# A change to a kernel

A Trainium2 kernel in Tile for eight cores. Each change is traced through the code before it is run; then its result is given, and at the end why.

## The inputs

From the reference program:

~~~python
kernel_name = 'mk_conv_seq_d1_conv_nhwc256_f00ea6'
~~~

The reference program's inputs, by name, type and shape, before any split over the cores:

~~~text
x: bfloat16 [16, 64, 64, 256]
L0_conv_qkv_w: bfloat16 [256, 768]
L0_conv_qkv_b: bfloat16 [768]
L0_conv_proj_w: bfloat16 [256, 256]
L0_conv_proj_b: bfloat16 [256]
L0_conv_n1_w: bfloat16 [256]
L0_conv_n1_b: bfloat16 [256]
L0_conv_n2_w: bfloat16 [256]
L0_conv_n2_b: bfloat16 [256]
L0_conv_mlp_w1: bfloat16 [256, 512]
L0_conv_mlp_b1: bfloat16 [512]
L0_conv_mlp_w2: bfloat16 [512, 256]
L0_conv_mlp_b2: bfloat16 [256]
~~~

## The kernel

This version passes the check below.

~~~python
import numpy as np
import concourse.bass as bass
import concourse.tile as tile
from concourse import mybir
from concourse.libnrt import ArmIdentity
from concourse.kernels.custom_comms.operand import get_peer_info
BF = mybir.dt.bfloat16
F32 = mybir.dt.float32
U16 = mybir.dt.uint16
ACT = mybir.ActivationFunctionType
ALU = mybir.AluOpType
POOL = mybir.EngineType.Pool
SP = mybir.EngineType.SP
NARM = 512
Q0 = [0, 9, 18, 27, 36, 45, 54]
QN = [9, 9, 9, 9, 9, 9, 10]
K0 = [0, 8, 17, 26, 35, 44, 53]
GROUPS = [[0, 1, 2, 3], [4, 5, 6]]
STYPE = [0, 1, 1, 1, 1, 1, 2]
SCALE = 32 ** -0.5
BIG = -30000.0
def input_shard_spec():
    return {"x": (("core_a", "core_b", "hbm"), None, None, None)}
def _rel(s, i):
    return min(max(i - 1, 0), 61) - K0[s]
def _mask_tables():
    left = np.zeros((128, 128), np.float32)
    for r in range(9):
        for a in range(11):
            for b in range(11):
                if not (r <= a <= r + 2):
                    left[r, a * 11 + b] = BIG
                if not (r <= b <= r + 2):
                    left[9 + r, a * 11 + b] = BIG
    offs = {}
    cols = []
    o = 0
    for ty, s in ((0, 0), (1, 1), (2, 6)):
        for gi, g in enumerate(GROUPS):
            offs[(ty, gi)] = o
            for blk in g:
                for i in range(Q0[s], Q0[s] + QN[s]):
                    for j in range(Q0[blk], Q0[blk] + QN[blk]):
                        v = np.zeros(32, np.float32)
                        v[_rel(s, i)] = 1.0
                        v[9 + _rel(blk, j)] = 1.0
                        cols.append(v)
                        o += 1
    right = np.stack(cols, axis=1)
    l4 = np.zeros((128, 128), np.float32)
    r4 = np.zeros((128, o), np.float32)
    for g in range(4):
        l4[32 * g:32 * g + 32] = left[:32]
        r4[32 * g:32 * g + 32] = right
    return l4, r4, offs, o
def kernel(tc, ins, outs):
    nc = tc.nc
    I = {k.replace("L0_conv_", ""): v for k, v in ins.items()}
    x2d = I["x"].rearrange("b h w c -> (b h w) c")
    out2d = outs[0].rearrange("b h w c -> (b h w) c")
    l4, r4, moffs, mtot = _mask_tables()
    l4_d = nc.inline_tensor(l4, name="mask_left")
    r4_d = nc.inline_tensor(r4, name="mask_right")
    eye_d = nc.inline_tensor(np.eye(128, dtype=np.float32), name="eye128")
    log2pa = {}
    for k in range(NARM):
        a = ArmIdentity(k, n=NARM)
        log2pa[(a.node_id_4, a.logical)] = a.pa
    from contextlib import ExitStack
    es = ExitStack()
    with es:
        sb = lambda name, bufs: es.enter_context(tc.sbuf_pool(name=name, bufs=bufs))
        es.enter_context(tc.manual_schedule(engines={mybir.EngineType.Activation}))
        cp = sb("const", 1)
        xp = sb("xp", 16)
        hp = sb("hp", 3)
        h2p = sb("h2p", 4)
        qkp = sb("qkp", 2)
        wp_ = sb("wp_", 1)
        vp = sb("vp", 2)
        pp = sb("pp", 2)
        rp = sb("rp", 2)
        tp = sb("tp", 2)
        gp = sb("gp", 4)
        op = sb("op", 2)
        sp = sb("sp", 2)
        psS = es.enter_context(tc.psum_pool(name="psS", bufs=1))
        psO = es.enter_context(tc.psum_pool(name="psO", bufs=1))
        psW = es.enter_context(tc.psum_pool(name="psW", bufs=2))
        xT = [[xp.tile([128, 2, 512], BF, name=f"xT{i}_{j}", tag="xT") for j in range(8)] for i in range(2)]
        def load(img):
            for j in range(8):
                nc.sync.dma_start_transpose(xT[img][j][:], x2d[img * 4096 + j * 512: img * 4096 + (j + 1) * 512, :])
        def const(shape, dt, name):
            return cp.tile(shape, dt, name=name)
        wqkv_raw = gp.tile([128, 2, 768], BF, name="wqkv_raw", tag="G")
        w1_raw = gp.tile([128, 2, 512], BF, name="w1_raw", tag="G")
        wqkv = const([128, 2, 768], BF, "wqkv")
        wp = const([128, 2, 256], BF, "wp")
        w1 = const([128, 2, 512], BF, "w1")
        w2 = const([128, 4, 256], BF, "w2")
        vecs = const([128, 18], BF, "vecs")
        vecf = const([128, 18], F32, "vecf")
        b1c = const([128, 4], BF, "b1c")
        b2b = const([128, 2, 256], BF, "b2b")
        ident = const([128, 128], BF, "ident")
        ml = const([128, 128], BF, "ml")
        mr = const([128, mtot], BF, "mr")
        ones = const([128, 32], BF, "ones")
        qkb = const([128, 2], F32, "qkb")
        pbe = const([128, 2], F32, "pbe")
        b1e = const([128, 4], F32, "b1e")
        vbb = const([128, 2], BF, "vbb")
        SET = "natural_log_exp_and_others"
        load(0)
        nc.scalar.preload_act_table_set(SET)
        with nc.allow_non_contiguous_dma("small vectors"):
            nc.scalar.dma_start(wqkv_raw[:], I["qkv_w"].rearrange("(k p) m -> p k m", p=128))
            for nm, c, n in (("n1_w", 0, 2), ("n1_b", 2, 2), ("n2_w", 4, 2), ("n2_b", 6, 2), ("qkv_b", 8, 6), ("proj_b", 14, 2)):
                nc.scalar.dma_start(vecs[:, c:c + n], I[nm].rearrange("(m p) -> p m", p=128))
            nc.gpsimd.dma_start(ml[:], l4_d[:])
            nc.gpsimd.dma_start(mr[:], r4_d[:])
            nc.gpsimd.dma_start(ident[:], eye_d[:])
            nc.sync.dma_start(wp[:], I["proj_w"].rearrange("(k p) m -> p k m", p=128))
            nc.sync.dma_start(w1_raw[:], I["mlp_w1"].rearrange("(k p) m -> p k m", p=128))
            nc.sync.dma_start(w2[:], I["mlp_w2"].rearrange("(k p) m -> p k m", p=128))
            nc.sync.dma_start(b1c[:], I["mlp_b1"].rearrange("(m p) -> p m", p=128))
            for t in range(2):
                nc.sync.dma_start(b2b[:, t, :], I["mlp_b2"][:].partition_broadcast(128))
        load(1)
        nc.vector.memset(ones[:], 1.0)
        nc.vector.tensor_copy(vecf[:, 0:16], vecs[:, 0:16])
        for k in range(2):
            nc.vector.tensor_scalar(wqkv[:, k, :], wqkv_raw[:, k, :], vecf[:, k:k + 1], None, op0=ALU.mult)
        def fold_bias(dst, w, m, src, add):
            pb = psW.tile([128, 512], F32, name="pw", tag="w")
            for k in range(2):
                nc.tensor.matmul(pb[:, 0:1], w[:, k, m * 128:(m + 1) * 128], src[k], start=(k == 0), stop=(k == 1))
            nc.vector.tensor_tensor(dst, pb[:, 0:1], add, op=ALU.add)
        def fold1():
            n1b = [vecs[:, 2 + k:3 + k] for k in range(2)]
            for m in range(2):
                fold_bias(qkb[:, m:m + 1], wqkv_raw, m, n1b, vecf[:, 8 + m:9 + m])
            for m in range(2):
                fold_bias(vbb[:, m:m + 1], wqkv_raw, 4 + m, n1b, vecf[:, 12 + m:13 + m])
        def fold2():
            for k in range(2):
                nc.vector.tensor_scalar(w1[:, k, :], w1_raw[:, k, :], vecf[:, 4 + k:5 + k], None, op0=ALU.mult)
            for m in range(2):
                fold_bias(pbe[:, m:m + 1], wp, m, [vbb[:, k:k + 1] for k in range(2)], vecf[:, 14 + m:15 + m])
            for m in range(4):
                fold_bias(b1e[:, m:m + 1], w1_raw, m, [vecs[:, 6 + k:7 + k] for k in range(2)], b1c[:, m:m + 1])
        class Asinh:
            def __init__(self, dst, src, before=None):
                self.dst, self.src, self.before = dst, src, before
            def prep(self):
                if self.before:
                    self.before()
                self.u = tp.tile([128, 2, 512], F32, name="u", tag="u")
                nc.gpsimd.tensor_tensor(self.u[:], self.src[:], self.src[:], op=ALU.mult)
            def p1(self):
                u, x = self.u, self.src
                nc.scalar.activation(u[:], u[:], ACT.Ln, bias=1.0)
                nc.scalar.activation(u[:], u[:], ACT.Exp, scale=0.5)
                sg = tp.tile([128, 2, 512], BF, name="sg", tag="sg")
                nc.vector.tensor_scalar(sg[:].bitcast(U16), x[:].bitcast(U16), 0x7FFF, None, op0=ALU.bitwise_and)
                nc.vector.tensor_tensor(u[:], sg[:], u[:], op=ALU.add)
            def p2(self):
                u, x = self.u, self.src
                sg = tp.tile([128, 2, 512], BF, name="sg", tag="sg")
                d = self.dst
                L = tp.tile([128, 2, 512], BF, name="L", tag="L")
                nc.scalar.activation(L[:], u[:], ACT.Ln)
                nc.vector.tensor_scalar(sg[:].bitcast(U16), x[:].bitcast(U16), 0x8000, 0x3F80, op0=ALU.bitwise_and, op1=ALU.bitwise_or)
                v = lambda t: t[:].rearrange("p k (r c) -> p k r c", c=64)
                nc.gpsimd.tensor_tensor(d, v(L), v(sg), op=ALU.mult)
        big = lambda nm: hp.tile([128, 64, 2, 64], BF, name=nm, tag="h")
        h1 = [None, None]
        A = [None, None]
        H2 = {}
        G = {}
        def a1(img, j):
            return Asinh(h1[img][:, 8 * j:8 * j + 8].rearrange("p r k c -> p k r c"), xT[img][j])
        def proj(img, j):
            for m in range(2):
                ps = psW.tile([128, 512], F32, name="pw", tag="w")
                for hh in range(2):
                    nc.tensor.matmul(ps[:].rearrange("p (r c) -> p r c", c=64), wp[:, hh, m * 128:(m + 1) * 128],
                                     A[img][:, 8 * j:8 * j + 8, hh, :], start=(hh == 0), stop=(hh == 1))
                xt = xT[img][j]
                nc.vector.scalar_tensor_tensor(xt[:, m, :], ps[:], pbe[:, m:m + 1], xt[:, m, :], op0=ALU.add, op1=ALU.add)
        def a2(img, j):
            H2[img, j] = h = h2p.tile([128, 2, 512], BF, name=f"h2_{img}_{j}", tag="h2")
            return Asinh(h[:].rearrange("p k (r c) -> p k r c", c=64), xT[img][j], before=lambda: proj(img, j))
        def qkv(img, s):
            hv = h1[img]
            Kt = qkp.tile([128, 2, 7, 121], BF, name="Kt", tag="K")
            Qt = qkp.tile([128, 2, 640], BF, name="Qt", tag="Q")
            Vt = vp.tile([128, 7, 256], BF, name="Vt", tag="V")
            Wt = wp_.tile([128, 2, 7, 121], BF, name="Wt", tag="W")
            work = []
            def window(b):
                nc.gpsimd.tensor_copy(Wt[:, :, b, :].rearrange("p k (r c) -> p k r c", c=11),
                                      hv[:, K0[s]:K0[s] + 11, :, K0[b]:K0[b] + 11].rearrange("p r k c -> p k r c"))
            def kproj(hh, b0, nb):
                ps = psW.tile([128, 512], F32, name="pw", tag="w")
                for k in range(2):
                    nc.tensor.matmul(ps[:, :nb * 121], wqkv[:, k, (2 + hh) * 128:(3 + hh) * 128],
                                     Wt[:, k, b0:b0 + nb, :].rearrange("p b t -> p (b t)"), start=(k == 0), stop=(k == 1))
                nc.vector.tensor_copy(Kt[:, hh, b0:b0 + nb, :].rearrange("p b t -> p (b t)"), ps[:, :nb * 121])
            def qproj(hh, r0, nr):
                ps = psW.tile([128, 512], F32, name="pw", tag="w")
                for k in range(2):
                    nc.tensor.matmul(ps[:, :nr * 64].rearrange("p (r c) -> p r c", c=64), wqkv[:, k, hh * 128:(hh + 1) * 128],
                                     hv[:, Q0[s] + r0:Q0[s] + r0 + nr, k, :], start=(k == 0), stop=(k == 1))
                nc.vector.tensor_scalar(Qt[:, hh, r0 * 64:(r0 + nr) * 64], ps[:, :nr * 64], qkb[:, hh:hh + 1], None, op0=ALU.add)
            def vproj(b0, nb):
                ps = psW.tile([128, 512], F32, name="pw", tag="w")
                for b in range(nb):
                    for k in range(2):
                        nc.tensor.matmul(ps[:121, b * 256:(b + 1) * 256], Wt[:, k, b0 + b, :], wqkv[:, k, 512:768], start=(k == 0), stop=(k == 1))
                nc.vector.tensor_copy(Vt[:121, b0:b0 + nb, :], ps[:121, :nb * 256].rearrange("p (b c) -> p b c", b=nb))
            def w4():
                for b in range(7):
                    window(b)
            n2 = QN[s] - 5
            work = [w4,
                    lambda: (qproj(0, 0, 5), qproj(0, 5, n2)),
                    lambda: (kproj(0, 0, 4), kproj(0, 4, 3)),
                    lambda: (vproj(0, 2), vproj(2, 2)),
                    lambda: (vproj(4, 2), vproj(6, 1)),
                    lambda: (qproj(1, 0, 5), qproj(1, 5, n2)),
                    lambda: (kproj(1, 0, 4), kproj(1, 4, 3))]
            return (Qt, Kt, Vt), work
        class HG:
            def __init__(self, img, s, gi, hh, QKV):
                self.img, self.s, self.gi, self.hh = img, s, gi, hh
                self.Qt, self.Kt, self.Vt = QKV
                self.grp = GROUPS[gi]
                self.nr = QN[s]
                self.offs = {}
                o = 0
                for b in self.grp:
                    self.offs[b] = o
                    o += self.nr * QN[b]
                self.n = o
            def scores(self):
                n, nr, hh, offs = self.n, self.nr, self.hh, self.offs
                mo = moffs[(STYPE[self.s], self.gi)]
                Qv = self.Qt[:].rearrange("p h (r c) -> p h r c", c=64)
                self.S = S = psS.tile([128, 4, 512], F32, name="S", tag="S")
                for g in range(4):
                    nc.tensor.matmul(S[:121, g, :n], ml[32 * g:32 * g + 18, :121], mr[32 * g:32 * g + 18, mo:mo + n],
                                     start=True, stop=False, tile_position=(32 * g, 0))
                for b in self.grp:
                    w = QN[b]
                    for g in range(4):
                        nc.tensor.matmul(S[:121, g, offs[b]:offs[b] + nr * w],
                                         self.Kt[32 * g:32 * g + 32, hh, b, :],
                                         Qv[32 * g:32 * g + 32, hh, 0:nr, Q0[b]:Q0[b] + w],
                                         start=False, stop=(b == self.grp[-1]), tile_position=(32 * g, 0))
            def exp(self):
                n = self.n
                self.P = P = pp.tile([128, 4, 360], BF, name="P", tag="P")
                nc.scalar.activation(P[:121, :, :n], self.S[:121, :, :n], ACT.Exp, scale=SCALE)
            def pv(self):
                n, nr, hh, offs, P = self.n, self.nr, self.hh, self.offs, self.P
                self.O = O = psO.tile([128, 512], F32, name="O", tag="O")
                self.D = D = psO.tile([128, 512], F32, name="D", tag="D")
                for g in range(4):
                    nc.tensor.matmul(D[32 * g:32 * g + 32, :n], ones[:121, :32], P[:121, g, :n],
                                     start=True, stop=True, tile_position=(0, 32 * g))
                for b in self.grp:
                    w = QN[b]
                    for g in range(4):
                        nc.tensor.matmul(O[32 * g:32 * g + 32, offs[b]:offs[b] + nr * w],
                                         self.Vt[:121, b, hh * 128 + 32 * g:hh * 128 + 32 * g + 32],
                                         P[:121, g, offs[b]:offs[b] + nr * w],
                                         start=True, stop=True, tile_position=(0, 32 * g))
            def norm(self):
                n, nr, hh, s, O = self.n, self.nr, self.hh, self.s, self.O
                r = rp.tile([128, 360], F32, name="r", tag="r")
                nc.scalar.activation(r[:, :n], self.D[:, :n], ACT.Ln)
                nc.scalar.activation(r[:, :n], r[:, :n], ACT.Exp, scale=-1.0)
                rows = A[self.img][:, Q0[s]:Q0[s] + nr, hh]
                runs = [(0, 4)] if self.gi == 0 else [(4, 2), (6, 1)]
                for b0, nb in runs:
                    w, lo = QN[b0], self.offs[b0]
                    hi = lo + nb * nr * w
                    src = lambda t: t[:, lo:hi].rearrange("p (b r c) -> p b r c", b=nb, c=w)
                    nc.vector.tensor_tensor(rows[:, :, Q0[b0]:Q0[b0] + nb * w].rearrange("p r (b c) -> p b r c", c=w),
                                            src(O), src(r), op=ALU.mult)
        def mlp1(img, j):
            g = gp.tile([128, 4, 512], BF, name="G", tag="G")
            S = psS.tile([128, 4, 512], F32, name="S", tag="S")
            h2 = H2[img, j]
            for m in range(4):
                for k in range(2):
                    nc.tensor.matmul(S[:, m, :], w1[:, k, m * 128:(m + 1) * 128], h2[:, k, :], start=(k == 0), stop=(k == 1))
                nc.scalar.activation(g[:, m, :], S[:, m, :], ACT.Gelu, bias=b1e[:, m:m + 1])
            G[img, j] = g
        def gelu_batch(img, js):
            nc.scalar.preload_act_table_set("gelu_and_others")
            for j in js:
                mlp1(img, j)
            nc.scalar.preload_act_table_set(SET)
        def mlp2(img, j, i):
            g, xt = G[img, j], xT[img][j]
            ps = psW.tile([128, 512], F32, name="pw", tag="w")
            for t in range(2):
                for k in range(4):
                    nc.tensor.matmul(ps[:, t * 256:(t + 1) * 256], g[:, k, i * 256 + t:i * 256 + 256:2], w2[:, k, :], start=(k == 0), stop=False)
                for c in range(2):
                    nc.tensor.matmul(ps[:, t * 256 + c * 128:t * 256 + (c + 1) * 128],
                                     xt[:, c, i * 256 + t:i * 256 + 256:2], ident[:], start=False, stop=(c == 1))
            ot = op.tile([128, 512], BF, name="ot", tag="ot")
            nc.vector.tensor_tensor(ot[:], ps[:], b2b[:].rearrange("p t c -> p (t c)"), op=ALU.add)
            send(img, j * 512 + i * 256, ot)
        def send(img, tok, ot):
            st = sp.tile([128, 7, 512], BF, name="st", tag="st")
            dst = lambda q: out2d[(q * 2 + img) * 4096 + tok:(q * 2 + img) * 4096 + tok + 256, :].rearrange("(p t) c -> p (t c)", t=2)
            with tc.collective(replica_groups=[list(range(8))], shared_outs=[st[:]], sems=1, alternate_barrier_sems=True) as cc:
                sem = cc.sems[0]
                for arm in tc.SwitchCoreId([POOL, SP], n=NARM):
                    r = arm.logical % 8
                    base = arm.logical - r
                    root = log2pa[(arm.node_id_4, base)]
                    if r != 0:
                        pi = get_peer_info(arm.pa, root)
                        cc.remote_dma(st[:, r - 1, :], ot[:], remote_sem=sem, pid=pi.peer_pid,
                                      routing_id=pi.peer_routing_id, dma_engine_mask=pi.peer_dma_mask)
                    else:
                        tot = sum(bin(get_peer_info(log2pa[(arm.node_id_4, base + q)], arm.pa).peer_dma_mask).count("1") for q in range(1, 8))
                        cc.wait_entry_barrier(synchronizes=[st[:]])
                        cc.wait_inc(sem, tot, acquire=[st[:]])
                        nc.sync.dma_start(dst(0), ot[:])
                        for q in range(1, 8):
                            nc.sync.dma_start(dst(q), st[:, q - 1, :])
        class Fill:
            def __init__(self, units):
                self.todo = [*units]
                self.half = False
                self.ready = False
            def step(self):
                if not self.todo:
                    return
                unit = self.todo[0]
                if not self.half:
                    if not self.ready:
                        unit.prep()
                    unit.p1()
                    self.half = True
                    self.ready = False
                    if len(self.todo) > 1:
                        self.todo[1].prep()
                        self.ready = True
                else:
                    unit.p2()
                    self.half = False
                    self.todo.pop(0)
            def add(self, units):
                first = not self.todo
                self.todo += units
                if self.todo and not self.ready and not (self.half and len(self.todo) < 2):
                    self.todo[1 if self.half else 0].prep()
                    self.ready = True
            def drain(self, n=99):
                while self.todo and n:
                    self.step()
                    n -= 1
        fill = Fill([])
        h1[0] = big("h1_0")
        fill.add([a1(0, 0), a1(0, 1), a1(0, 2)])
        fill.drain(1)
        fold1()
        fill.drain()
        A[0] = big("A0")
        h1[1] = big("h1_1")
        units = {}
        for s in range(5):
            units[s] = [(a1, 0, s + 3)]
            units[7 + s] = [(a1, 1, s + 3)]
        units[5] = [(a1, 1, 0), (a1, 1, 1)]
        units[6] = [(a1, 1, 2)]
        units[7] += [(a2, 0, 0)]
        units[8] += [(a2, 0, 1), (a2, 0, 2)]
        units[9] += [(a2, 0, 3)]
        units[10] += [(a2, 0, 4)]
        units[11] += [(a2, 0, 5), (a2, 0, 6)]
        units[12] = [(a2, 0, 7)]
        units[13] = []
        gelu_after = {9: (0, range(0, 4)), 12: (0, range(4, 8))}
        pieces = {10: [(0, 0, 0), (0, 0, 1), (0, 1, 0)], 11: [(0, 1, 1), (0, 2, 0), (0, 2, 1)],
                  12: [(0, 3, 0), (0, 3, 1)], 13: [(0, 4, 0), (0, 4, 1), (0, 5, 0), (0, 5, 1)]}
        nxt, work = qkv(0, 0)
        for w in work:
            w()
        hgs = []
        prev = None
        cur = [HG(0, 0, gi, hh, nxt) for hh in range(2) for gi in range(2)]
        cur[0].scores()
        for g in range(14):
            img, s = divmod(g, 7)
            if g == 7:
                A[1] = big("A1")
                fold2()
            if g + 1 < 14:
                nxt, work = qkv(*divmod(g + 1, 7))
                work[0]()
                work = work[1:]
                after = [HG(*divmod(g + 1, 7), gi, hh, nxt) for hh in range(2) for gi in range(2)]
            else:
                work, after = [], []
            fill.add([f(a, b) for f, a, b in units[g]])
            steps = 2 * len(units[g])
            pcs = [*pieces.get(g, [])]
            wq = [*work]
            for i in range(4):
                hg = cur[i]
                hg.exp()
                if i < 3:
                    cur[i + 1].scores()
                elif after:
                    while wq:
                        wq.pop(0)()
                    if g not in gelu_after:
                        after[0].scores()
                if prev:
                    prev.norm()
                hg.pv()
                prev = hg
                for _ in range(2):
                    if wq and i < 3:
                        wq.pop(0)()
                if pcs:
                    mlp2(*pcs.pop(0))
                k = (steps * (i + 1)) // 4 - (steps * i) // 4
                fill.drain(k)
            cur = after
            if g in gelu_after:
                im, js = gelu_after[g]
                gelu_batch(im, js)
                after[0].scores()
        prev.norm()
        mlp2(0, 6, 0)
        mlp2(0, 6, 1)
        mlp2(0, 7, 0)
        mlp2(0, 7, 1)
        last = None
        for js in (range(0, 2), range(2, 5), range(5, 8)):
            fill.add([a2(1, j) for j in js])
            fill.drain()
            gelu_batch(1, js)
            for j in js:
                mlp2(1, j, 0)
                mlp2(1, j, 1)
~~~

## The check

Each version is built for the chip and then run in the instruction-level simulator with its race detector on. The run must end, and the outputs must be finite and agree with the reference within bounds. A version can fail by a data race, a semaphore race, a deadlock, NaN or inf, wrong values, a read of memory that it has not written, or a refusal by the build. The simulator fills memory that was never written with NaN and refuses most reads of bytes that still belong to an earlier tile. Tile gives a tile its slot at its first write; tiles of one tag take their slots in the order in which the code first writes them, while other ready work may be reordered; a deadlock over slots is found when the kernel is built. The race detector takes semaphore waits and drains, with what follows from them, as order. Queue order serves between TensorE's matmuls and transposes, except in the row-tile case below; on another engine it does not order a compute instruction's write after an earlier compute instruction's read, whatever the distance. It also counts as data races, when nothing orders them, two engines on one PSUM bank and 32-partition quadrant, reads included; two matmuls from different row tiles of one tiling mode into one bank and quadrant; and two Pool instructions in which different Q7 cores both read or both write the same 16 partitions, the cores being counted from each operand's start partition. A wait on an engine's compute instruction covers its earlier compute instructions. Most reads of SBUF or PSUM bytes last written under another tensor's name are refused, padding included.

## Change 1, to the kernel above

~~~diff
--- before.py
+++ after.py
@@ -70,13 +70,13 @@
     es = ExitStack()
     with es:
         sb = lambda name, bufs: es.enter_context(tc.sbuf_pool(name=name, bufs=bufs))
-        es.enter_context(tc.manual_schedule(engines={mybir.EngineType.Activation}))
+        es.enter_context(tc.manual_schedule(engines={mybir.EngineType.Activation, mybir.EngineType.PE}))
         cp = sb("const", 1)
         xp = sb("xp", 16)
         hp = sb("hp", 3)
         h2p = sb("h2p", 4)
         qkp = sb("qkp", 2)
-        wp_ = sb("wp_", 1)
+        wp_ = sb("wp_", 2)
         vp = sb("vp", 2)
         pp = sb("pp", 2)
         rp = sb("rp", 2)
@@ -87,6 +87,7 @@
         psS = es.enter_context(tc.psum_pool(name="psS", bufs=1))
         psO = es.enter_context(tc.psum_pool(name="psO", bufs=1))
         psW = es.enter_context(tc.psum_pool(name="psW", bufs=2))
+        S = psS.tile([128, 4, 512], F32, name="S", tag="S")
         xT = [[xp.tile([128, 2, 512], BF, name=f"xT{i}_{j}", tag="xT") for j in range(8)] for i in range(2)]
         def load(img):
             for j in range(8):
@@ -112,14 +113,24 @@
         b1e = const([128, 4], F32, "b1e")
         vbb = const([128, 2], BF, "vbb")
         SET = "natural_log_exp_and_others"
-        load(0)
+        def load(img, js):
+            for j in js:
+                nc.sync.dma_start_transpose(xT[img][j][:], x2d[img * 4096 + j * 512: img * 4096 + (j + 1) * 512, :])
+        load(0, range(2))
         nc.scalar.preload_act_table_set(SET)
         with nc.allow_non_contiguous_dma("small vectors"):
-            nc.scalar.dma_start(wqkv_raw[:], I["qkv_w"].rearrange("(k p) m -> p k m", p=128))
-            for nm, c, n in (("n1_w", 0, 2), ("n1_b", 2, 2), ("n2_w", 4, 2), ("n2_b", 6, 2), ("qkv_b", 8, 6), ("proj_b", 14, 2)):
-                nc.scalar.dma_start(vecs[:, c:c + n], I[nm].rearrange("(m p) -> p m", p=128))
+            vec = lambda nm, c, n: nc.gpsimd.dma_start(vecs[:, c:c + n], I[nm].rearrange("(m p) -> p m", p=128))
+            nc.sync.dma_start(wqkv_raw[:], I["qkv_w"].rearrange("(k p) m -> p k m", p=128))
+            vec("n1_w", 0, 2)
+            vec("n1_b", 2, 2)
+            vec("qkv_b", 8, 6)
+            load(0, range(2, 4))
             nc.gpsimd.dma_start(ml[:], l4_d[:])
             nc.gpsimd.dma_start(mr[:], r4_d[:])
+            load(0, range(4, 8))
+            vec("n2_w", 4, 2)
+            vec("n2_b", 6, 2)
+            vec("proj_b", 14, 2)
             nc.gpsimd.dma_start(ident[:], eye_d[:])
             nc.sync.dma_start(wp[:], I["proj_w"].rearrange("(k p) m -> p k m", p=128))
             nc.sync.dma_start(w1_raw[:], I["mlp_w1"].rearrange("(k p) m -> p k m", p=128))
@@ -127,11 +138,13 @@
             nc.sync.dma_start(b1c[:], I["mlp_b1"].rearrange("(m p) -> p m", p=128))
             for t in range(2):
                 nc.sync.dma_start(b2b[:, t, :], I["mlp_b2"][:].partition_broadcast(128))
-        load(1)
+        load(1, range(8))
         nc.vector.memset(ones[:], 1.0)
-        nc.vector.tensor_copy(vecf[:, 0:16], vecs[:, 0:16])
-        for k in range(2):
-            nc.vector.tensor_scalar(wqkv[:, k, :], wqkv_raw[:, k, :], vecf[:, k:k + 1], None, op0=ALU.mult)
+        def fold0():
+            nc.vector.tensor_copy(vecf[:, 0:4], vecs[:, 0:4])
+            nc.vector.tensor_copy(vecf[:, 8:14], vecs[:, 8:14])
+            for k in range(2):
+                nc.vector.tensor_scalar(wqkv[:, k, :], wqkv_raw[:, k, :], vecf[:, k:k + 1], None, op0=ALU.mult)
         def fold_bias(dst, w, m, src, add):
             pb = psW.tile([128, 512], F32, name="pw", tag="w")
             for k in range(2):
@@ -144,6 +157,8 @@
             for m in range(2):
                 fold_bias(vbb[:, m:m + 1], wqkv_raw, 4 + m, n1b, vecf[:, 12 + m:13 + m])
         def fold2():
+            nc.vector.tensor_copy(vecf[:, 4:8], vecs[:, 4:8])
+            nc.vector.tensor_copy(vecf[:, 14:16], vecs[:, 14:16])
             for k in range(2):
                 nc.vector.tensor_scalar(w1[:, k, :], w1_raw[:, k, :], vecf[:, 4 + k:5 + k], None, op0=ALU.mult)
             for m in range(2):
@@ -151,13 +166,14 @@
             for m in range(4):
                 fold_bias(b1e[:, m:m + 1], w1_raw, m, [vecs[:, 6 + k:7 + k] for k in range(2)], b1c[:, m:m + 1])
         class Asinh:
-            def __init__(self, dst, src, before=None):
+            def __init__(self, dst, src, before=None, eng=None):
                 self.dst, self.src, self.before = dst, src, before
+                self.eng = eng or nc.gpsimd
             def prep(self):
                 if self.before:
                     self.before()
                 self.u = tp.tile([128, 2, 512], F32, name="u", tag="u")
-                nc.gpsimd.tensor_tensor(self.u[:], self.src[:], self.src[:], op=ALU.mult)
+                self.eng.tensor_tensor(self.u[:], self.src[:], self.src[:], op=ALU.mult)
             def p1(self):
                 u, x = self.u, self.src
                 nc.scalar.activation(u[:], u[:], ACT.Ln, bias=1.0)
@@ -173,14 +189,14 @@
                 nc.scalar.activation(L[:], u[:], ACT.Ln)
                 nc.vector.tensor_scalar(sg[:].bitcast(U16), x[:].bitcast(U16), 0x8000, 0x3F80, op0=ALU.bitwise_and, op1=ALU.bitwise_or)
                 v = lambda t: t[:].rearrange("p k (r c) -> p k r c", c=64)
-                nc.gpsimd.tensor_tensor(d, v(L), v(sg), op=ALU.mult)
+                self.eng.tensor_tensor(d, v(L), v(sg), op=ALU.mult)
         big = lambda nm: hp.tile([128, 64, 2, 64], BF, name=nm, tag="h")
         h1 = [None, None]
         A = [None, None]
         H2 = {}
         G = {}
-        def a1(img, j):
-            return Asinh(h1[img][:, 8 * j:8 * j + 8].rearrange("p r k c -> p k r c"), xT[img][j])
+        def a1(img, j, eng=None):
+            return Asinh(h1[img][:, 8 * j:8 * j + 8].rearrange("p r k c -> p k r c"), xT[img][j], eng=eng)
         def proj(img, j):
             for m in range(2):
                 ps = psW.tile([128, 512], F32, name="pw", tag="w")
@@ -226,10 +242,10 @@
             n2 = QN[s] - 5
             work = [w4,
                     lambda: (qproj(0, 0, 5), qproj(0, 5, n2)),
+                    lambda: (qproj(1, 0, 5), qproj(1, 5, n2)),
                     lambda: (kproj(0, 0, 4), kproj(0, 4, 3)),
                     lambda: (vproj(0, 2), vproj(2, 2)),
                     lambda: (vproj(4, 2), vproj(6, 1)),
-                    lambda: (qproj(1, 0, 5), qproj(1, 5, n2)),
                     lambda: (kproj(1, 0, 4), kproj(1, 4, 3))]
             return (Qt, Kt, Vt), work
         class HG:
@@ -248,7 +264,6 @@
                 n, nr, hh, offs = self.n, self.nr, self.hh, self.offs
                 mo = moffs[(STYPE[self.s], self.gi)]
                 Qv = self.Qt[:].rearrange("p h (r c) -> p h r c", c=64)
-                self.S = S = psS.tile([128, 4, 512], F32, name="S", tag="S")
                 for g in range(4):
                     nc.tensor.matmul(S[:121, g, :n], ml[32 * g:32 * g + 18, :121], mr[32 * g:32 * g + 18, mo:mo + n],
                                      start=True, stop=False, tile_position=(32 * g, 0))
@@ -262,7 +277,7 @@
             def exp(self):
                 n = self.n
                 self.P = P = pp.tile([128, 4, 360], BF, name="P", tag="P")
-                nc.scalar.activation(P[:121, :, :n], self.S[:121, :, :n], ACT.Exp, scale=SCALE)
+                nc.scalar.activation(P[:121, :, :n], S[:121, :, :n], ACT.Exp, scale=SCALE)
             def pv(self):
                 n, nr, hh, offs, P = self.n, self.nr, self.hh, self.offs, self.P
                 self.O = O = psO.tile([128, 512], F32, name="O", tag="O")
@@ -292,7 +307,6 @@
                                             src(O), src(r), op=ALU.mult)
         def mlp1(img, j):
             g = gp.tile([128, 4, 512], BF, name="G", tag="G")
-            S = psS.tile([128, 4, 512], F32, name="S", tag="S")
             h2 = H2[img, j]
             for m in range(4):
                 for k in range(2):
@@ -370,87 +384,82 @@
                     n -= 1
         fill = Fill([])
         h1[0] = big("h1_0")
-        fill.add([a1(0, 0), a1(0, 1), a1(0, 2)])
+        fill.add([a1(0, 0, nc.vector), a1(0, 1, nc.vector)])
         fill.drain(1)
-        fold1()
+        fold0()
         fill.drain()
-        A[0] = big("A0")
-        h1[1] = big("h1_1")
-        units = {}
-        for s in range(5):
-            units[s] = [(a1, 0, s + 3)]
-            units[7 + s] = [(a1, 1, s + 3)]
-        units[5] = [(a1, 1, 0), (a1, 1, 1)]
-        units[6] = [(a1, 1, 2)]
-        units[7] += [(a2, 0, 0)]
-        units[8] += [(a2, 0, 1), (a2, 0, 2)]
-        units[9] += [(a2, 0, 3)]
-        units[10] += [(a2, 0, 4)]
-        units[11] += [(a2, 0, 5), (a2, 0, 6)]
-        units[12] = [(a2, 0, 7)]
-        units[13] = []
-        gelu_after = {9: (0, range(0, 4)), 12: (0, range(4, 8))}
-        pieces = {10: [(0, 0, 0), (0, 0, 1), (0, 1, 0)], 11: [(0, 1, 1), (0, 2, 0), (0, 2, 1)],
-                  12: [(0, 3, 0), (0, 3, 1)], 13: [(0, 4, 0), (0, 4, 1), (0, 5, 0), (0, 5, 1)]}
         nxt, work = qkv(0, 0)
         for w in work:
             w()
-        hgs = []
+        fill.add([a1(0, 2, nc.vector)])
+        fill.drain()
+        fold1()
+        A[0] = big("A0")
+        h1[1] = big("h1_1")
+        units = {g: [] for g in range(14)}
+        for c in range(3, 16):
+            units[c - 3].append((a1, c // 8, c % 8))
+        for c in range(6):
+            units[1 + c].append((a2, 0, c))
+            units[8 + c].append((a2, 1, c))
+        units[7] += [(a2, 0, 6), (a2, 0, 7)]
+        gelu_after = {4: (0, range(0, 4)), 7: (0, range(4, 8)), 11: (1, range(0, 4)), 13: (1, range(4, 6))}
         prev = None
         cur = [HG(0, 0, gi, hh, nxt) for hh in range(2) for gi in range(2)]
         cur[0].scores()
+        pcs = []
         for g in range(14):
             img, s = divmod(g, 7)
+            if g == 1:
+                fold2()
             if g == 7:
                 A[1] = big("A1")
-                fold2()
             if g + 1 < 14:
                 nxt, work = qkv(*divmod(g + 1, 7))
                 work[0]()
-                work = work[1:]
+                wq = work[1:]
                 after = [HG(*divmod(g + 1, 7), gi, hh, nxt) for hh in range(2) for gi in range(2)]
             else:
-                work, after = [], []
-            fill.add([f(a, b) for f, a, b in units[g]])
-            steps = 2 * len(units[g])
-            pcs = [*pieces.get(g, [])]
-            wq = [*work]
+                wq, after = [], []
+            mine = units[g]
+            steps = 2 * len(mine)
+            quota = -(-len(pcs) // 3)
             for i in range(4):
                 hg = cur[i]
                 hg.exp()
                 if i < 3:
                     cur[i + 1].scores()
-                elif after:
-                    while wq:
-                        wq.pop(0)()
-                    if g not in gelu_after:
-                        after[0].scores()
+                elif after and g not in gelu_after:
+                    after[0].scores()
                 if prev:
                     prev.norm()
+                if i == 0:
+                    fill.add([f(a, b) for f, a, b in mine])
+                if wq:
+                    wq.pop(0)()
                 hg.pv()
                 prev = hg
-                for _ in range(2):
-                    if wq and i < 3:
-                        wq.pop(0)()
-                if pcs:
+                if wq and i < 2:
+                    wq.pop(0)()
+                if i > 0 and quota > 0 and pcs:
                     mlp2(*pcs.pop(0))
-                k = (steps * (i + 1)) // 4 - (steps * i) // 4
-                fill.drain(k)
+                    quota -= 1
+                fill.drain((steps * (i + 1)) // 4 - (steps * i) // 4)
             cur = after
             if g in gelu_after:
+                if g == 13:
+                    prev.norm()
+                    fill.add([a2(1, 6)])
                 im, js = gelu_after[g]
                 gelu_batch(im, js)
-                after[0].scores()
-        prev.norm()
-        mlp2(0, 6, 0)
-        mlp2(0, 6, 1)
-        mlp2(0, 7, 0)
-        mlp2(0, 7, 1)
-        last = None
-        for js in (range(0, 2), range(2, 5), range(5, 8)):
-            fill.add([a2(1, j) for j in js])
-            fill.drain()
-            gelu_batch(1, js)
-            for j in js:
-                mlp2(1, j, 0)
-                mlp2(1, j, 1)
+                pcs += [(im, j, i) for j in js for i in range(2)]
+                if after:
+                    after[0].scores()
+        fill.add([a2(1, 7)])
+        while pcs:
+            mlp2(*pcs.pop(0))
+        fill.drain()
+        gelu_batch(1, range(6, 8))
+        for j in (6, 7):
+            for i in range(2):
+                mlp2(1, j, i)
~~~

### Trace

1. Hunks in order.
 - The manual schedule gains the PE engine beside Activation.
 - `wp_` goes from 1 to 2 slots of tag W.
 - One `S` tile (4 PSUM banks) is made once and replaces every later `psS.tile`.
 - `load` takes a list of chunks, and weight and vector DMAs change order and queue.
 - `vecf` is filled in two parts, by `fold0` and `fold2`.
 - `Asinh` gains `eng`.
 - The `work` list in `qkv` moves the second qproj forward.
 - `scores`, `exp` and `mlp1` use the shared `S`.
 - The main program is reordered: fold0, qkv(0,0), a1(0,2), fold1, new `units`, new `gelu_after`, and a `pcs` list with a `quota` that feeds mlp2.

2. PSUM space. S is 4 x 2 KiB = 4 banks, O and D one bank each, and tag w has two. That is 8 of 8, as before. The W tile is 2·7·121·2 = 3388 bytes per partition, so one more slot is small growth.

3. Does a single S lose the waits that slot release gave? `scores` writes `S[:121, g, ...]` and `exp` reads `S[:121, :, :n]`. The next `scores` follows that read in program order within the same tile, so a write-after-read dependency remains between PE and Activation. `mlp1` writes bank m and Gelu reads bank m, so consecutive m touch different banks. In `scores`, row tile 32g always goes to bank g, so two of its row tiles never meet in one bank. This closes on the tracked accesses to S.

4. DMA and vector parts. `vecf[:, 0:4]` and `[:, 8:14]` come from `fold0`, after n1_w, n1_b and qkv_b are loaded. `vecf[:, 4:8]` and `[:, 14:16]` come from `fold2`, which now runs at g == 1, before the first `a2` is added in that group (`if i == 0: fill.add(...)`). Every destination of these load DMAs is SBUF. The transposes all stay on `nc.sync`, so there is only one transposing stream.

5. `nc.vector` as `eng`: tensor_tensor with SBUF operands is legal there. `u` is F32 and the source BF; nothing changes but the engine.

6. The startup order. Who writes `qkb` before its first read? `fold_bias(qkb[:, m:m + 1], ...)` is only in `fold1`. The new order is `fold0()`, `fill.drain()`, then `qkv(0, 0)` with `for w in work: w()`, then a1(0,2), then `fold1()`. Inside that work, qproj executes `nc.vector.tensor_scalar(Qt..., qkb[:, hh:hh + 1], None, op0=ALU.add)`. So the first two pairs of qproj read `qkb` in program order before anything has written it. The earlier program had `fold1()` ahead of this. This is a real fault: the simulated bytes would be unwritten, and the write in `fold1` is ordered after the read as write-after-read. It cannot be rescued by reordering.

7. The loop's qkv pops. `wq` holds six items: qproj0, qproj1, kproj0, vproj a, vproj b, kproj1. i=0 pops two, i=1 two, i=2 one, i=3 one. At i=3 `after[0].scores()` precedes the kproj1 pop, but after[0] has hh = 0 and needs only qproj0 and kproj0. The first hh = 1 scores are at i=1 of the next group. Closed.

8. The h tag, 3 slots: h1_0, A0, h1_1, A1. A1 is first written by a norm at g=7, i=1. The last reads of h1_0 are in qkv(0,6), at g=5. Closed.

9. The h2 tag, 4 slots. (0,0) to (0,3) are written in g=1..4 and consumed by the batch after g=4. (0,4) and (0,5) come in g=5 and 6, (0,6) and (0,7) in g=7, and the batch follows g=7. Four are live at most. Closed.

10. The G tag, 4 slots. wqkv_raw and w1_raw are finished with by fold1 and by fold2 at g=1. The batch after g=4 writes G for (0,0) to (0,3), filling all four slots, and appends 8 pieces to `pcs`. Are these consumed before the batch after g=7 needs four more? `quota = -(-len(pcs) // 3)` is recomputed in every group:
 - g=5: len 8, quota 3, pops at i=1,2,3: (0,0,0), (0,0,1), (0,1,0). 5 remain.
 - g=6: len 5, quota 2, pops (0,1,1), (0,2,0). 3 remain.
 - g=7: len 3, quota 1, pops (0,2,1). 2 remain: (0,3,0) and (0,3,1).
 So G[0,3] still has two readers to come when `gelu_batch(0, range(4, 8))` begins.

11. Follow that batch. G[0,4], G[0,5] and G[0,6] take the slots of G[0,0], G[0,1] and G[0,2], whose pieces are all issued earlier. G[0,7] needs the slot of G[0,3], which is released only after `mlp2(0,3,0)` and `mlp2(0,3,1)`. Its first write is the Gelu activation in `mlp1(0,7)`.

12. Can mlp2(0,3,*) run ahead? Its matmuls are on PE, now in the manual schedule, so they stay in code order. After the batch comes `after[0].scores()`, and the pieces are popped only in g=8, from i=1. Those scores overwrite S bank 0, which must first be read by Gelu of (0,7), m = 0. That Gelu waits for the slot of G[0,3]. Hence: Gelu(0,7) waits for mlp2(0,3); mlp2(0,3) stands behind scores on PE; scores waits for Gelu(0,7). The cycle closes, and Activation, also in code order, offers no way round.

13. Later batches, briefly. After g=7 eight more pieces join the two left. g=8: 10, quota 4, but only i=1,2,3 pop, so 3. This matters no more, since the build would not get past g=7.

14. Weighing. Two certain faults exist: `qkb` read before its first write, and a slot cycle on tag G. The unwritten read shows as such when the simulator runs. The slot cycle is found while the kernel is being built, which is earlier. If the early read instead blocked on `qkb` having no slot, its write waits for the read, again a cycle at the build. The forecast is a deadlock, with the unwritten `qkb` as the runner-up.

Verdict before the run: it deadlocks (chance of passing: 2 in 100).

### Result

The version deadlocked.

~~~text
concourse.bass_interp.DeadlockException: Deadlock detected!
Tile G_9307 (needed by I-9310, InstActivation from kernel.py::314) is waiting for a slot of tag 'G' (without tag= or offset=, a tile's tag is its name) of pool 'gp' (bufs=4); all of that tag's slots are held by G_1759, G_9268, G_9281, G_9294.
If the tiles on a line above must be live at the same time, raise bufs= for their tag or give some of them another tag.
Core 0, ins I-9311, InstMatmult from kernel.py::313 deadlocked waiting for instruction I-9310, InstActivation from kernel.py::314 to complete in instruction I-9311
Core 0, ins I-9312, InstMatmult from kernel.py::313 deadlocked waiting for instruction I-9310, InstActivation from kernel.py::314 to complete in instruction I-9312
Core 0, ins I-9312, InstMatmult from kernel.py::313 deadlocked waiting for instruction I-9311, InstMatmult from kernel.py::313 to start in instruction I-9312
Core 0, ins I-9313, InstActivation from kernel.py::314 deadlocked waiting for instruction I-9312, InstMatmult from kernel.py::313 to complete in instruction I-9313
Core 0, ins I-9313, InstActivation from kernel.py::314 deadlocked waiting for instruction I-9310, InstActivation from kernel.py::314 to start in instruction I-9313
Core 0, ins I-9314, InstMatmult from kernel.py::313 deadlocked waiting for instruction I-9312, InstMatmult from kernel.py::313 to start in instruction I-9314
Core 0, ins I-9315, InstMatmult from kernel.py::313 deadlocked waiting for instruction
~~~

## Trying a fix

Steps 10 to 12 found it: I-9310, waiting for G_9307, is Gelu(0,7), m = 0; G_1759 is G[0,3]. The repair must drain `pcs` before every batch, g=11 included. Step 6's early `qkb` read and the late image-1 `a1` units, read by `window` too soon, are mended too.

~~~diff
--- before.py
+++ after.py
@@ -389,4 +389,5 @@
         fold0()
         fill.drain()
+        fold1()
         nxt, work = qkv(0, 0)
         for w in work:
@@ -394,10 +395,9 @@
         fill.add([a1(0, 2, nc.vector)])
         fill.drain()
-        fold1()
         A[0] = big("A0")
         h1[1] = big("h1_1")
         units = {g: [] for g in range(14)}
         for c in range(3, 16):
-            units[c - 3].append((a1, c // 8, c % 8))
+            units[c - 3 - c // 8].append((a1, c // 8, c % 8))
         for c in range(6):
             units[1 + c].append((a2, 0, c))
@@ -448,4 +448,6 @@
             cur = after
             if g in gelu_after:
+                while pcs:
+                    mlp2(*pcs.pop(0))
                 if g == 13:
                     prev.norm()
~~~

Every G reader now precedes the batch that reuses its slot, and `fold1` writes `qkb` before qproj. At g=6, `window` reads rows 0 to 10 of `h1_1`; chunk 1 came later in that group, so image 1 moves one group ahead, as its later windows need. `h1_1` starts at g=4 in the third h slot, and A1 still takes the slot of `h1_0`. The other tags close in code order; the collectives and the PE order remain the risk. Chance of passing: 82 in 100.

The patched version passed the check.

The run confirms the patch as a whole; no run tested a hunk alone, and the patched version was not run on a chip. The patch cures the fault. It gives up the late `fold1()`, and two pieces at g=7 now stand on PE before the batch. "must drain `pcs` before every batch" is too strong: the batch after g=13 needs two slots, already free. The `quota` line is another place to mend.

## Why change 1 failed

The rule is that, on an engine kept in code order, the last reader of an old tile may not stand behind an instruction that waits, directly or through others, for the write that needs its slot. It comes from the slot rule together with `tc.manual_schedule`, which now holds PE. Before the change PE was free of it, and `pieces` issued 3, 3 and 2 pieces in groups 10 to 12, all eight before the batch after g=12.

The reading of the code found a further fault, beside the slot cycle and the early `qkb` read: a window may read only chunks whose `a1` is issued before it. In the failing version `qkv(1, 0)` reads rows 0 to 10 of `h1_1` at the start of g=6, while rows 8 to 15 come from `(a1, 1, 1)`, added later in that group. The windows at g=7 to g=12 miss their last chunk in the same way. The build stopped first, so no run showed it.

On a chip. The build stops while the instructions are being ordered, so no program exists and nothing reaches a chip.

The trace in hindsight. The forecast was right. Steps 10 to 12 decided it, and their counts 3, 2, 1 with two pieces left recompute.

Step 14, "Two certain faults exist", is false: there are three. The third is the image-1 windows, which read chunks of `h1_1` before their `a1`; no step checked this.

Step 12 names "scores" as the PE blocker; the message shows PE already stopped at the mlp1 matmul I-9311.

The `qkb` fault of step 6 is real in the code, but no run showed it; in the patched version `fold1()` precedes the work. Step 14's `qkb` slot cycle was a guess, and the message does not report it.

To carry over. When a rate rule for draining pieces is changed, or an engine is fixed to code order, run the drain count group by group up to the next batch, and check that, on an engine kept in code order, no old tile's last reader stands behind an instruction that waits for the write that needs its slot. When work is moved, check which chunks its first read needs.
